# A change to a kernel

A Trainium2 kernel in raw Bass. Each change is traced through the code before it is run; then its result is given, and at the end why.

## The inputs

The reference program's inputs, by name, type and shape:

~~~text
x: float32 [8, 192, 128, 128]
L0_conv_V_w: float32 [192, 192]
L0_conv_V_b: float32 [192]
L0_conv_QK_w: float32 [384, 192]
L0_conv_QK_b: float32 [384]
L0_conv_proj_w: float32 [192, 192]
L0_conv_proj_b: float32 [192]
L0_conv_meta_w1: float32 [2, 256]
L0_conv_meta_b1: float32 [256]
L0_conv_meta_w2: float32 [256, 6]
L0_conv_meta_b2: float32 [6]
L1_conv_merge_w: float32 [192, 192, 1, 1]
L1_conv_merge_b: float32 [192]
~~~

## The kernel

This version passes the check below. Parts that the changes do not touch are left out, as marked.

~~~python
from contextlib import ExitStack
import numpy as np
# ... lines 3 to 8 stand in the diff
C = 192
CA, CB = 128, 64
NH, HD, WS = 6, 32, 8
N = WS * WS
G, CG = 32, 6
EPS = 1e-5
NF = 94
HID = 256
ROWS = 4
STAT = 512
LOAD = 4096
NLOAD = 3
def fourier():
    n = np.arange(WS)
    rows, cols = np.meshgrid(n, n, indexing="ij")
    forward, inverse = [], []
    scale = HD ** -0.5 / N
    for u in range(WS):
        for v in range(WS):
            if (-u % WS, -v % WS) < (u, v):
                continue
            theta = (2 * np.pi / WS * ((u * rows + v * cols) % WS)).ravel()
            c, s = np.cos(theta), np.sin(theta)
            if (-u % WS, -v % WS) == (u, v):
                forward.append(np.round(c))
                inverse.append(scale * np.round(c))
# ... lines 35 to 37 left out
    return np.array(forward).T, np.array(inverse)
def constants(B):
    forward, inverse = fourier()
    fwd = np.zeros((2, N, 2, NF))
    for w in range(2):
        fwd[w, :, w] = forward
    coords = np.stack(np.meshgrid(np.arange(WS), np.arange(WS), indexing="ij")).reshape(2, -1)
    rp = (coords[:, :, None] - coords[:, None, :]).astype(np.float32)
    rp = np.sign(rp) * np.log1p(np.abs(rp))
    channel, group = np.arange(C), np.arange(min(B * G, 128))
    return {
        "fwd": fwd.reshape(128, 2 * NF),
# ... lines 50 to 56 stand in the diff
def program(nc, x, out, w):
    B, _, H, W = x.shape
    assert W == 128 and H % 16 == 0
    NP = H * W // 128
    SPAIRS = W // 16
    UN = 2 * SPAIRS
    NB = NP // UN
    LAST = 3
    PW = W + 2
    NCH = H // ROWS
    CE = ROWS * W
    TG = min(B * G, 128)
    NT = B * G // TG
    NIMG = TG // G
    GS = CG * H * W
# ... lines 72 to 79 stand in the diff
            return ctx.enter_context(nc.semaphore(name))
        plane = (H + 2) * PW
        x1 = sb("x1", [128, max(2 * plane, 3 * N * N + NLOAD * LOAD + GS // STAT * 6)])
        x1a = x1[:, 0:plane].rearrange("p (r c) -> p r c", c=PW)
# ... lines 84 to 100 stand in the diff
        posb = sb("posb", [128, NH, N])
        gst, gsel = sb("gst", [TG, 8]), sb("gsel", [TG, 2, NIMG])
# ... lines 103 to 118 stand in the diff
        bn0 = x1[0:TG, 3 * N * N + NLOAD * LOAD:][:, 0:GS // STAT * 6].rearrange("p (k n) -> p k n", n=6)
        def z(t, k):
            return xs[0:CA if t == 0 else CB, t, 0, k * CE:(k + 1) * CE]
        def res(t, k):
            return xs[0:CA if t == 0 else CB, t, 1, k * CE:(k + 1) * CE]
        b_qk, b_v, b_t, b_o, b_s, b_p = ps("b_qk", 1), ps("b_v", 1), ps("b_t", 2), ps("b_o", 1), ps("b_s", 2), ps("b_p", 1)
        const_in = sem("const_in")
        image_sent = sem("image_sent")
        ld_in = [sem(f"ld_in{k}") for k in range(NLOAD)]
        strip_in = [sem(f"strip_in{k}") for k in range(2)]
        out_sent = [sem(f"out_sent{k}") for k in range(2)]
        sbuf_zero, psum_zero, hid_mm, hid_relu, pos_mm = map(sem, ("sbuf_zero", "psum_zero", "hid_mm", "hid_relu", "pos_mm"))
        ld_read, gsel_done, spread_mm, spread_out = map(sem, ("ld_read", "gsel_done", "spread_mm", "spread_out"))
        dve_chain, var_done, sqrt_done = map(sem, ("dve_chain", "var_done", "sqrt_done"))
# ... lines 133 to 149 stand in the diff
            (pb[:, 0:1], w["projb"][0:CA]), (pb[0:CB, 1:2], w["projb"][CA:C]),
            (mb[:, 0:1], w["mergeb"][0:CA]), (mb[0:CB, 1:2], w["mergeb"][CA:C]),
            (qkvb[:, :], w["qkvb"]), (fwd[:, :, :], w["fwd"].rearrange("p (w f) -> p w f", w=2)),
            (inv[:, :], w["inv"]), (ident[:, :], w["ident"]), (spread[:, :], w["spread"]),
# ... lines 154 to 173 stand in the diff
            for dst, src in loads:
                sp.dma_start(dst, src).then_inc(const_in, 16)
            xg = x.rearrange("b (g c) h w -> (b g) (c h w)", g=G)
            for t in range(NT):
                for c in range(NL):
                    n = t * NL + c
                    if n >= NLOAD:
                        sp.wait_ge(ld_read, n - NLOAD + 1)
                    sp.dma_start(ld[:, n % NLOAD, :], xg[t * TG:(t + 1) * TG, c * LOAD:(c + 1) * LOAD]
                                 ).then_inc(ld_in[n % NLOAD], 16)
            def strip(b, s, k):
                rows = bass.ds(s * WS, WS)
                sp.dma_start(xs[:, 0, k, :].rearrange("p (r c) -> p r c", c=W), x[b, 0:CA, rows, :]
                             ).then_inc(strip_in[k], 16)
                sp.dma_start(xs[0:CB, 1, k, :].rearrange("p (r c) -> p r c", c=W), x[b, CA:C, rows, :]
                             ).then_inc(strip_in[k], 16)
            with sp.Fori(0, B) as b:
                for k in range(2):
                    strip(b, k, k)
                with sp.Fori(1, NB) as d:
                    for k in range(2):
                        sp.wait_ge(x1_done, b * NP + d * UN + ((k + 1) * SPAIRS - UN))
                        strip(b, d * 2 + k, k)
                def send(k, n, q, first):
                    rows = bass.ds(q * ROWS, ROWS)
                    sp.wait_ge(fin_a, n + 1)
                    sp.dma_start(out[b, 0:CA, rows, :], res(0, k).rearrange("p (r c) -> p r c", c=W)
                                 ).then_inc(out_sent[k], 16)
                    sp.wait_ge(fin_b, n + 1)
                    sp.dma_start(out[b, CA:C, rows, :], res(1, k).rearrange("p (r c) -> p r c", c=W)
                                 ).then_inc(out_sent[k], 16)
                chunk_loop(sp, b, send)
                for k in range(2):
                    sp.wait_ge(out_sent[k], b * (16 * NCH) + 16 * NCH)
                sp.sem_inc(image_sent, 1)
        @block.tensor
        def _(pe):
            mm = nc.tensor.matmul
# ... lines 212 to 214 left out
            for k in range(N * N // 512):
                for t in range(2):
                    if k:
                        pe.wait_ge(hid_relu, 2 * k + t - 1)
                    mm(b_t[:, t * 512:(t + 1) * 512], mw1[:, t * 128:(t + 1) * 128],
                       rp[:, k * 512:(k + 1) * 512], start=True, stop=True).then_inc(hid_mm, 1)
            pe.wait_ge(hid_relu, 2 * (N * N // 512))
            for m in range(N):
                for t in range(2):
                    for half in range(2):
                        mm(b_qk[half * N:(half + 1) * N, m * NH:(m + 1) * NH], hid[:, t, m * N:(m + 1) * N],
                           mw2[:, t, :], start=(m == 0 and t == 0), stop=False, skip_group_check=True)
            mm(b_qk[:, 0:N * NH], ones[0:1, :], mb2[:, :], start=False, stop=True,
               skip_group_check=True).then_inc(pos_mm, 1)
            for t in range(NT):
                pe.wait_ge(gsel_done, t + 1)
                rhs = gsel[:, :, :].rearrange("p s i -> p (s i)")
# ... lines 232 to 246 stand in the diff
                    mm(o[:, 0:hi - lo], ones[0:1, :], qkvb[:, lo:hi], start=True, stop=False)
                    mm(o[:, 0:hi - lo], negmean[:, 0, :], wn[:, 0, lo:hi], start=False, stop=False)
                    last = mm(o[:, 0:hi - lo], negmean[0:CB, 1, :], wn[0:CB, 1, lo:hi], start=False, stop=True)
                last.then_inc(bias_mm, 1)
# ... lines 251 to 270 stand in the diff
                            pe.wait_ge(yT_out, g - 2)
                        for t in range(3):
                            last = nc.tensor.transpose(
# ... lines 274 to 282 stand in the diff
                            pe.wait_ge(x1_done, g - 3)
                        ya = yT[:, 0:128].rearrange("p (w r c) -> p r w c", w=2, c=WS)
                        yb = yT[0:CB, 128:256].rearrange("p (w r c) -> p r w c", w=2, c=WS)
                        mm(b_o[:, 0:128], wp[:, 0, 0:CA], ya, start=True, stop=False)
                        mm(b_o[:, 0:128], wp[0:CB, 1, 0:CA], yb, start=False, stop=True)
                        mm(b_o[0:CB, 128:256], wp[:, 0, CA:C], ya, start=True, stop=False)
# ... lines 289 to 300 stand in the diff
                        pe.wait_ge(vbd_dve, g - 1)
                        for t in range(3):
                            p, c = (t % 2) * 64, (t // 2) * 128
                            for win in range(2):
                                last = mm(b_p[p:p + 64, c + win * N:c + (win + 1) * N], vbd[:, (j - 2) % 4, win, t, :],
                                          probsT[:, t, win, :], start=True, stop=True)
                        last.then_inc(y_mm, 1)
# ... lines 308 to 317 stand in the diff
                def channels(weights, field, width):
                    rhs = sm[:, field:field + width, :]
                    mm(b_v[:, 0:width], weights[:, 0, 0:CA], rhs[:, :, 0], start=True, stop=False)
                    mm(b_v[:, 0:width], weights[0:CB, 1, 0:CA], rhs[0:CB, :, 1], start=False, stop=True)
                    mm(b_v[0:CB, 64:64 + width], weights[:, 0, CA:C], rhs[:, :, 0], start=True, stop=False)
                    return mm(b_v[0:CB, 64:64 + width], weights[0:CB, 1, CA:C], rhs[0:CB, :, 1], start=False, stop=True)
                pe.wait_ge(st_mean, b + 1)
                channels(mates, 0, 2).then_inc(mean_mm, 1)
                pe.wait_ge(st_dev, b + 1)
                channels(mates, 4, 1).then_inc(dev_mm, 1)
                pe.wait_ge(norm1_w, b + 1)
                channels(mn, 2, 1).then_inc(mbias_mm, 1)
                def merge(k, n, q, first):
# ... lines 331 to 337 stand in the diff
                    last.then_inc(merge_mm, 1)
                chunk_loop(pe, b, merge)
        @block.vector
        def _(dve):
            V = nc.vector
            V.memset(b_o[:, :], 0.0).then_inc(psum_zero, 1)
            chain = [0, 0]
            def link(ins):
                chain[1] += 1
                ins.then_inc(dve_chain, 1)
                dve.wait_ge(dve_chain, chain[0] + chain[1])
            def rstd(var, sd, r, t, wait):
                link(V.tensor_scalar(var, var, EPS, None, ALU.add))
                V.tensor_copy(t, var).then_inc(var_done, 1)
                dve.wait_ge(sqrt_done, wait)
                link(V.reciprocal(r, sd))
                link(V.tensor_tensor(t, var, r, ALU.mult))
                link(V.tensor_tensor(t, t, r, ALU.mult))
                link(V.tensor_scalar(t, t, -0.5, 1.5, ALU.mult, ALU.add))
                link(V.tensor_tensor(r, r, t, ALU.mult))
            dve.wait_ge(const_in, 16 * len(loads))
            dve.wait_ge(sbuf_zero, 1)
            for t in range(NT):
                for c in range(NL):
                    n = t * NL + c
                    dve.wait_ge(ld_in[n % NLOAD], 16 * (n // NLOAD + 1))
                    for i in range(LOAD // STAT):
                        last = V.bn_stats(bn0[:, c * (LOAD // STAT) + i, :], ld[:, n % NLOAD, i * STAT:(i + 1) * STAT])
                    last.then_inc(ld_read, 1)
                dve.wait_ge(ld_read, (t + 1) * NL)
                link(V.bn_aggr(gst[:, 0:2], bn0[:, :, :].rearrange("p k n -> p (k n)")))
                rstd(gst[:, 1:2], gst[:, 2:3], gst[:, 3:4], gst[:, 4:5], t + 1)
                V.tensor_scalar(gsel[:, 0, :], image[:, :], gst[:, 0:1], None, ALU.mult)
                V.tensor_scalar(gsel[:, 1, :], image[:, :], gst[:, 3:4], None, ALU.mult).then_inc(gsel_done, 1)
# ... lines 372 to 390 stand in the diff
                V.tensor_copy(biases[:, 0:2 * C], b_qk[:, 0:2 * C])
                V.tensor_copy(biases[:, 2 * C:], b_v[:, 0:C]).then_inc(bias_done, 1)
                dve.wait_ge(bias_done, b + 1)
                def stages(j, g, s, on):
                    if on(0):
# ... lines 396 to 402 stand in the diff
                        dve.wait_ge(s_mm, g)
                        V.tensor_tensor(pr.rearrange(order, h=2),
                                        b_s[:, :].rearrange("p (h c) -> p h c", h=2)[:, :, 0:3 * N]
                                        .rearrange("p h (i m) -> p h i m", m=N),
                                        posb[:, :, :].rearrange(order, h=2), ALU.add).then_inc(s_out, 1)
                        dve.wait_ge(s_out, g)
                        V.tensor_reduce(smax[:, (j - 1) % 2, :], pr, AX.X, ALU.max).then_inc(max_done, 1)
                    if on(3):
                        i = j - 3
                        row, col, k = (s + i // SPAIRS) * WS + 1, (i % SPAIRS) * 16, (i % UN) // SPAIRS
                        dve.wait_ge(proj_mm, g - 2)
                        for t, n, xt in ((0, CA, x1a), (1, CB, x1b)):
                            last = V.scalar_tensor_tensor(
                                out=xt[:, bass.ds(row, WS), col + 1:col + 17],
                                in0=b_o[0:n, t * 128:(t + 1) * 128].rearrange("p (r c) -> p r c", c=16),
                                scalar=pb[0:n, t:t + 1],
                                in1=xs[0:n, t, k, :].rearrange("p (r c) -> p r c", c=W)[:, :, col:col + 16],
                                op0=ALU.add, op1=ALU.add)
                        last.then_inc(x1_done, 1)
# ... lines 422 to 433 stand in the diff
                            for half in range(2):
                                V.bn_stats(bn1[0:n, t, bass.ds((s + i // SPAIRS) * 2 + half, 1), :],
                                           xt[:, bass.ds(row + half * ROWS, ROWS), 1:W + 1])
                    if on(1):
                        dve.wait_ge(exp_done, g)
                        V.tensor_reduce(ssum[:, (j - 1) % 2, :], probs[:, (j - 1) % 2, :, :], AX.X, ALU.add
# ... lines 440 to 446 stand in the diff
                    last = V.bn_aggr(sm[0:n, 0:2, t], bn1[0:n, t, :, :].rearrange("p k n -> p (k n)"))
                last.then_inc(st_mean, 1)
                dve.wait_ge(mean_mm, b + 1)
                V.tensor_copy(sm[:, 2:4, 0], b_v[:, 0:2])
                link(V.tensor_copy(sm[0:CB, 2:4, 1], b_v[0:CB, 64:66]))
                link(V.tensor_tensor(sm[:, 4, :], sm[:, 0, :], sm[:, 2, :], ALU.subtract))
                V.tensor_tensor(sm[:, 4, :], sm[:, 4, :], sm[:, 4, :], ALU.mult).then_inc(st_dev, 1)
                dve.wait_ge(dev_mm, b + 1)
                link(V.tensor_tensor(sm[:, 5, 0:1], b_v[:, 0:1], sm[:, 3, 0:1], ALU.add))
                link(V.tensor_tensor(sm[0:CB, 5, 1:2], b_v[0:CB, 64:65], sm[0:CB, 3, 1:2], ALU.add))
                rstd(sm[:, 5, :], sm[:, 6, :], sm[:, 7, :], sm[:, 4, :], b + NT + 1)
                for t, n, xt in ((0, CA, x1a), (1, CB, x1b)):
                    last = V.tensor_scalar(mn[0:n, t, :], wm[0:n, t, :], sm[0:n, 7, t:t + 1], None, ALU.mult)
                    for edge in (0, PW - 1):
                        V.tensor_scalar(xt[:, :, edge], ones[0:n, 0:1].broadcast_to([n, H + 2]), sm[0:n, 2, t:t + 1],
                                        None, ALU.mult)
                    for edge in (0, H + 1):
                        last = V.tensor_scalar(xt[:, edge, 1:PW - 1], ones[0:n, 0:1].broadcast_to([n, W]),
                                               sm[0:n, 2, t:t + 1], None, ALU.mult)
                last.then_inc(norm1_w, 1)
                dve.wait_ge(mbias_mm, b + 1)
                link(V.tensor_tensor(mc[:, 0:1], mb[:, 0:1], b_v[:, 0:1], ALU.subtract))
                link(V.tensor_tensor(mc[0:CB, 1:2], mb[0:CB, 1:2], b_v[0:CB, 64:65], ALU.subtract))
                V.tensor_copy(sm[:, 4, :], mc[:, :]).then_inc(mc_done, 1)
                assert chain[1] - chained == PER_IMAGE
# ... lines 472 to 483 stand in the diff
                        last = V.scalar_tensor_tensor(out=zz[t], in0=xt[:, rows, 1:W + 1], scalar=5.0, in1=zz[t],
                                                      op0=ALU.mult, op1=ALU.subtract)
                    last.then_inc(z_done, 1)
                def result(k, n, q, first):
# ... lines 488 to 497 stand in the diff
                result(0, n0, 0, True)
                with dve.Fori(1, NCH // 2) as d:
                    n, q = b * NCH + d * 2, d * 2
                    stencil(0, n, q, False)
                    result(1, n - 1, q - 1, None)
# ... lines 503 to 509 stand in the diff
            def copy(o, i):
                return A.activation(o, i, ACT.Copy)
            for k in range(N * N // 512):
                for t in range(2):
                    act.wait_ge(hid_mm, 2 * k + t + 1)
                    A.activation(hid[:, t, k * 512:(k + 1) * 512], b_t[:, t * 512:(t + 1) * 512], ACT.Relu,
                                 bias=mb1[:, t:t + 1]).then_inc(hid_relu, 1)
            for t in range(NT):
# ... lines 518 to 535 stand in the diff
                        copy(probsT[:, :, :, :].rearrange("p t w n -> p (t w n)"), b_p[:, 0:NH * N]).then_inc(pT_out, 1)
                    if on(0):
                        for win in range(2):
# ... lines 539 to 545 stand in the diff
                        A.activation(pr, pr, ACT.Exp).then_inc(exp_done, 1)
                    if on(2):
                        act.wait_ge(y_mm, g - 1)
# ... lines 549 to 575 stand in the diff
            with pool.Fori(0, B) as b:
                def stages(j, g, s, on):
                    if on(1):
                        pr = probs[:, (j - 1) % 2, :, :]
                        pool.wait_ge(max_done, g)
                        P.tensor_tensor(pr, pr, smax[:, (j - 1) % 2, :].unsqueeze(2).broadcast_to([128, NH, N]),
                                        ALU.subtract).then_inc(sub_done, 1)
                    if on(1):
# ... lines 584 to 614 stand in the diff
    a = {k: np.asarray(v) for k, v in inputs.items()}
    x = a["x"]
    arrays = {
        "x": x,
        "wqkvT": np.ascontiguousarray(np.concatenate([a["L0_conv_QK_w"], a["L0_conv_V_w"]]).T),
        "qkvb": np.concatenate([a["L0_conv_QK_b"], a["L0_conv_V_b"]])[None],
        "projT": np.ascontiguousarray(a["L0_conv_proj_w"].T),
        "projb": a["L0_conv_proj_b"][:, None],
        "mergeT": np.ascontiguousarray(a["L1_conv_merge_w"][:, :, 0, 0].T),
        "mergeb": a["L1_conv_merge_b"][:, None],
        "w1": a["L0_conv_meta_w1"],
        "b1": np.ascontiguousarray(a["L0_conv_meta_b1"].reshape(-1, 128).T),
        "w2": a["L0_conv_meta_w2"],
        "b2": np.tile(a["L0_conv_meta_b2"], N)[None],
    }
    for name, value in constants(x.shape[0]).items():
        arrays[name] = np.ascontiguousarray(value, dtype=np.float32)
    nc = bacc.Bacc("TRN2", target_bir_lowering=False, num_devices=1)
    w = {name: nc.dram_tensor("in_" + name, value.shape, F32, kind="ExternalInput").ap()
# ... lines 634 to 638 left out
~~~

## The check

Each version is built for the chip and then run in the instruction-level simulator with its race detector on. The run must end, and the outputs must be finite and agree with the reference within bounds. A version can fail by a data race, a semaphore race, a deadlock, NaN or inf, wrong values, a read of memory that it has not written, or a refusal by the build. The simulator fills memory that was never written with NaN and refuses most reads of bytes that still belong to an earlier tile.

## Change 1, to the kernel above

~~~diff
--- before.py
+++ after.py
@@ -3,6 +3,7 @@
 import concourse.bass as bass
 from concourse import mybir
 F32 = mybir.dt.float32
+F32R = mybir.dt.float32r
 ALU = mybir.AluOpType
 ACT = mybir.ActivationFunctionType
 AX = mybir.AxisListType
@@ -50,7 +51,7 @@
         "inv": inverse,
         "rp": rp.transpose(0, 2, 1).reshape(2, N * N),
         "ident": np.eye(128),
-        "spread": group[:, None] % G == channel[None] // CG,
+        "spread": group[:, None] % G == np.concatenate([channel, channel[CA:]])[None] // CG,
         "image": group[:, None] // G == np.arange(len(group) // G)[None],
         "mates": (channel[:, None] // CG == channel[None] // CG) / CG,
     }
@@ -72,8 +73,8 @@
     NL = GS // LOAD
     assert NL % NLOAD == 0 and CE == STAT
     with ExitStack() as ctx:
-        def sb(name, shape):
-            return ctx.enter_context(nc.sbuf_tensor(name, shape, F32))
+        def sb(name, shape, dtype=F32):
+            return ctx.enter_context(nc.sbuf_tensor(name, shape, dtype))
         def ps(name, banks):
             return ctx.enter_context(nc.psum_tensor(name, [128, 512 * banks], F32))
         def sem(name):
@@ -84,17 +85,33 @@
         x1b = x1[0:CB, plane:2 * plane].rearrange("p (r c) -> p r c", c=PW)
         xs = sb("xs", [128, 2, 2, WS * W])
         wq = sb("wq", [128, 2, 3 * C])
-        wn = sb("wn", [128, 2, 3 * C])
+        wnh, wnl = sb("wnh", [128, 2, 3 * C], F32R), sb("wnl", [128, 2, 3 * C], F32R)
         wp = sb("wp", [128, 2, C])
         wm = sb("wm", [128, 2, C])
         mn = sb("mn", [128, 2, C])
         qkvb = sb("qkvb_row", [1, 3 * C])
-        biases = sb("biases", [128, 3 * C])
-        negmean = sb("negmean", [128, 2, 128])
+        shared = sb("shared", [128, 2624])
+        at = [0]
+        def share(*dims):
+            n = int(np.prod(dims))
+            at[0] += n
+            a = shared[:, at[0] - n:at[0]]
+            if len(dims) == 1:
+                return a
+            names = "abcd"[:len(dims)]
+            return a.rearrange(f"p ({' '.join(names)}) -> p {' '.join(names)}", **dict(zip(names, dims)))
+        biases = share(3 * C)
+        qk = share(2 * C)
+        probs = share(2, NH, N)
+        probsT = share(3, 2, N)
+        wn = shared[:, 5 * C:11 * C].rearrange("p (t n) -> p t n", t=2)
+        negmean = share(2, 128)
+        assert at[0] <= 2624
+        diag = shared[:, 0:4 * (ROWS + 1) * (W + 1)].rearrange("p (t k r c) -> p t k r c", t=2, k=2, c=W + 1)
         pb, mb, mc = sb("pb", [128, 2]), sb("mb", [128, 2]), sb("mc", [128, 2])
         fwd, inv = sb("fwd_sb", [128, 2, NF]), sb("inv_sb", [NF, N])
         ident, ones = sb("ident_sb", [128, 128]), sb("ones", [128, 128])
-        spread, image = sb("spread_sb", [TG, C]), sb("image_sb", [TG, NIMG])
+        spread, image = sb("spread_sb", [TG, 256]), sb("image_sb", [TG, NIMG])
         mates = sb("mates_sb", [128, 2, C])
         mw1, mb1 = sb("mw1", [2, HID]), sb("mb1", [128, HID // 128])
         mw2, mb2 = sb("mw2", [128, HID // 128, NH]), sb("mb2", [1, N * NH])
@@ -103,16 +120,14 @@
         st0 = sb("st0", [128, 2, 2, B])
         sm = sb("sm", [128, 8, 2])
         bn1 = sb("bn1", [128, 2, NCH, 6])
-        xw = sb("xw", [128, 2, 4, 128])
-        qk = sb("qk", [128, 2 * C])
-        v = sb("v", [128, 4, 256])
+        xh, xl, xhl = (sb(name, [128, 2, 128], F32R) for name in ("xh", "xl", "xhl"))
+        vt = sb("vt", [N, 2, 3, 2, 2, HD])
         vbd = sb("vbd", [128, 4, 2, 3, 64])
-        qh, prod = sb("qh", [NF, 2, C]), sb("prod", [NF, 2, C])
-        vT, oT, yT = sb("vT", [128, 256]), sb("oT", [128, 256]), sb("yT", [128, 256])
-        probs = sb("probs", [128, 2, NH, N])
+        vT = sb("vT", [128, 3, N])
+        obd = sb("obd", [128, 3, 2, N])
+        yT = sb("yT", [128, 256])
+        qh, prod = sb("qh", [NF, 2, C]), sb("prod", [NF, 3, 2, 2, HD])
         smax, ssum, srec = sb("smax", [128, 2, NH]), sb("ssum", [128, 2, NH]), sb("srec", [128, 2, NH])
-        probsT = sb("probsT", [128, 3, 2, N])
-        ud = sb("ud", [128, 2, CE])
         rp = x1[0:2, 0:N * N]
         hid = x1[:, N * N:3 * N * N].rearrange("p (t n) -> p t n", t=2)
         ld = x1[0:TG, 3 * N * N:3 * N * N + NLOAD * LOAD].rearrange("p (k n) -> p k n", k=NLOAD)
@@ -133,17 +148,18 @@
         norm0_w, bias_mm, bias_done = map(sem, ("norm0_w", "bias_mm", "bias_done"))
         mc_done, st_mean, st_dev, norm1_w, mean_mm, dev_mm, mbias_mm = map(sem, (
             "mc_done", "st_mean", "st_dev", "norm1_w", "mean_mm", "dev_mm", "mbias_mm"))
-        xw_done, s_half, qk_mm, v_mm, t_mm, vT_mm, s_mm, pT_mm, y_mm, proj_mm, o_mm = map(sem, (
-            "xw_done", "s_half", "qk_mm", "v_mm", "t_mm", "vT_mm", "s_mm", "pT_mm", "y_mm", "proj_mm", "o_mm"))
+        qk_mm, v_mm, t_mm, vT_mm, s_mm, pT_mm, y_mm, proj_mm, o_mm = map(sem, (
+            "qk_mm", "v_mm", "t_mm", "vT_mm", "s_mm", "pT_mm", "y_mm", "proj_mm", "o_mm"))
         qk_out, v_out, prod_done, s_out, max_done, sum_done, rec_done, x1_done = map(sem, (
             "qk_out", "v_out", "prod_done", "s_out", "max_done", "sum_done", "rec_done", "x1_done"))
-        qh_out, vT_out, exp_done, pT_out, yT_out, oT_out, vbd_act, vbd_dve = map(sem, (
-            "qh_out", "vT_out", "exp_done", "pT_out", "yT_out", "oT_out", "vbd_act", "vbd_dve"))
+        xh_done, xl_done, xhl_done, qh_out, vT_out, exp_done, pT_out, yT_out, oT_out, vbd_act, vbd_dve = map(sem, (
+            "xh_done", "xl_done", "xhl_done", "qh_out", "vT_out", "exp_done", "pT_out", "yT_out", "oT_out", "vbd_act", "vbd_dve"))
         sub_done, norm_done = map(sem, ("sub_done", "norm_done"))
-        ud_done, lr_done, nb_done, z_done, merge_mm, resb_done, fin_a, fin_b = map(sem, (
-            "ud_done", "lr_done", "nb_done", "z_done", "merge_mm", "resb_done", "fin_a", "fin_b"))
+        diag_done, nb_done, z_done, merge_mm, resb_done, fin_a, fin_b = map(sem, (
+            "diag_done", "nb_done", "z_done", "merge_mm", "resb_done", "fin_a", "fin_b"))
         loads = [
             (wq[:, 0], w["wqkvT"][0:CA]), (wq[0:CB, 1], w["wqkvT"][CA:C]),
+            (wq[CB:128, 1], w["wqkvT"][CA:C]),
             (wp[:, 0], w["projT"][0:CA]), (wp[0:CB, 1], w["projT"][CA:C]),
             (wm[:, 0], w["mergeT"][0:CA]), (wm[0:CB, 1], w["mergeT"][CA:C]),
             (mates[:, 0], w["mates"][0:CA]), (mates[0:CB, 1], w["mates"][CA:C]),
@@ -154,20 +170,28 @@
             (image[:, :], w["image"]), (rp, w["rp"]), (mw1[:, :], w["w1"]), (mb1[:, :], w["b1"]),
             (mw2[:, :, :], w["w2"].rearrange("(t p) h -> p t h", p=128)), (mb2[:, :], w["b2"]),
         ]
-        def pair_loop(eng, b, stages):
+        def pair_loop(eng, b, stages, last=LAST):
             for j in range(UN):
                 stages(j, b * NP + j, 0, lambda lag, j=j: lag <= j)
             with eng.Fori(1, NB) as d:
                 for j in range(UN):
                     stages(j, b * NP + d * UN + j, d * 2, lambda lag: True)
-            for j in range(LAST):
+            for j in range(last):
                 stages(j, b * NP + NP + j, 2 * NB, lambda lag, j=j: lag > j)
+        def ahead(first, stages):
+            def both(j, g, s, on):
+                if on(0):
+                    first(j, g, s, on)
+                stages(j - 1, g - 1, s, lambda lag: on(lag + 1))
+            return both
         def chunk_loop(eng, b, stages):
             for k in range(2):
                 stages(k, b * NCH + k, k, True)
             with eng.Fori(1, NCH // 2) as d:
                 for k in range(2):
                     stages(k, b * NCH + d * 2 + k, d * 2 + k, False)
+        def pixels(t, k, c):
+            return xs[0:CA if t == 0 else CB, t, k, :].rearrange("p (r w c) -> p w r c", r=WS, c=WS)[:, c:c + 2]
         block = ctx.enter_context(nc.Block())
         @block.sync
         def _(sp):
@@ -232,15 +256,7 @@
                 if t:
                     pe.wait_ge(spread_out, t)
                 mm(b_v[:, 0:2 * NIMG], spread[:, 0:CA], rhs, start=True, stop=True)
-                mm(b_v[0:CB, 64:64 + 2 * NIMG], spread[:, CA:C], rhs, start=True, stop=True).then_inc(spread_mm, 1)
-            def scores(heads):
-                for h in heads:
-                    p, o, c = 32 * (h % 4), 128 * (h // 4), (h % 2) * 512 + (h // 2) * N
-                    for win in range(2):
-                        cols = slice(o + win * N, o + (win + 1) * N)
-                        last = mm(b_s[win * N:(win + 1) * N, c:c + N], oT[p:p + HD, cols], vT[p:p + HD, cols],
-                                  start=True, stop=True)
-                return last
+                mm(b_v[:, 64:64 + 2 * NIMG], spread[:, CA:256], rhs, start=True, stop=True).then_inc(spread_mm, 1)
             with pe.Fori(0, B) as b:
                 pe.wait_ge(norm0_w, b + 1)
                 for o, lo, hi in ((b_qk, 0, 2 * C), (b_v, 2 * C, 3 * C)):
@@ -251,20 +267,29 @@
                 pe.wait_ge(bias_done, b + 1)
                 def stages(j, g, s, on):
                     if on(0):
-                        pe.wait_ge(xw_done, g + 1)
-                        xa, xb = xw[:, 0, j % 4, :], xw[0:CB, 1, j % 4, :]
-                        mm(b_qk[:, 0:2 * C], xa, wn[:, 0, 0:2 * C], start=True, stop=False)
-                        mm(b_qk[:, 0:2 * C], xb, wn[0:CB, 1, 0:2 * C], start=False, stop=True).then_inc(qk_mm, 1)
+                        pe.wait_ge(xl_done, g + 1)
+                        pe.wait_ge(xhl_done, g + 1)
+                        e = j % 2
+                        products = [(xh[:, e, :], wnh, 0), (xl[:, e, :], wnh, 0), (xh[:, e, :], wnl, 0),
+                                    (xhl[:, e, :], wnh, 1), (xhl[:, e, :], wnl, 1)]
+                        def project(o, lo, hi):
+                            for n, (xx, ww, t) in enumerate(products):
+                                last = mm(o[:, 0:hi - lo], xx, ww[:, t, lo:hi], start=(n == 0), stop=(n == 4))
+                            return last
+                        project(b_qk, 0, 2 * C).then_inc(qk_mm, 1)
                         if on(1):
                             pe.wait_ge(vT_out, g)
-                        mm(b_v[:, 0:C], xa, wn[:, 0, 2 * C:], start=True, stop=False)
-                        mm(b_v[:, 0:C], xb, wn[0:CB, 1, 2 * C:], start=False, stop=True).then_inc(v_mm, 1)
+                        project(b_v, 2 * C, 3 * C).then_inc(v_mm, 1)
                     if on(1):
                         pe.wait_ge(vT_out, g)
                         pe.wait_ge(oT_out, g)
                         if on(2):
                             pe.wait_ge(s_out, g - 1)
-                        scores((0, 4, 1, 5)).then_inc(s_half, 1)
+                        for h in range(NH):
+                            p, c = (h % 2) * 64, (h % 2) * 512 + (h // 2) * N
+                            last = mm(b_s[:, c:c + N], obd[p:p + 64, h // 2, :, :].rearrange("p w n -> p (w n)"),
+                                      vT[p:p + 64, h // 2, :], start=True, stop=True)
+                        last.then_inc(s_mm, 1)
                     if on(2):
                         pe.wait_ge(norm_done, g - 1)
                         if on(3):
@@ -274,9 +299,6 @@
                                 b_p[:, t * 128:(t + 1) * 128],
                                 probs[:, j % 2, 2 * t:2 * t + 2, :].rearrange("p h m -> p (h m)"), ident[:, :])
                         last.then_inc(pT_mm, 1)
-                    if on(1):
-                        pe.wait_ge(s_half, g)
-                        scores((2, 3)).then_inc(s_mm, 1)
                     if on(3):
                         pe.wait_ge(yT_out, g - 2)
                         if not on(1):
@@ -289,12 +311,15 @@
                         mm(b_o[0:CB, 128:256], wp[0:CB, 1, CA:C], yb, start=False, stop=True).then_inc(proj_mm, 1)
                     if on(0):
                         pe.wait_ge(qk_out, g + 1)
+                        pe.wait_ge(v_out, g + 1)
                         for win in range(2):
                             mm(b_t[0:NF, win * 512:win * 512 + 2 * C], fwd[:, win, :], qk[:, :],
                                start=True, stop=True).then_inc(t_mm, 1)
-                        pe.wait_ge(v_out, g + 1)
-                        nc.tensor.transpose(b_v[:, 256:384], v[:, j % 4, 0:128], ident[:, :])
-                        nc.tensor.transpose(b_v[:, 384:512], v[:, j % 4, 128:256], ident[:, :]).then_inc(vT_mm, 1)
+                        for t in range(3):
+                            last = nc.tensor.transpose(
+                                b_v[:, 256 + t * N:256 + (t + 1) * N],
+                                vt[:, j % 2, t, :, :, :].rearrange("p h w d -> p (h w d)"), ident[0:N, 0:N])
+                        last.then_inc(vT_mm, 1)
                     if on(2):
                         pe.wait_ge(pT_out, g - 1)
                         pe.wait_ge(vbd_act, g - 1)
@@ -308,10 +333,10 @@
                     if on(0):
                         if on(3):
                             pe.wait_ge(x1_done, g - 2)
-                        for win in range(2):
-                            pe.wait_ge(prod_done, g * 2 + win + 1)
-                            mm(b_o[:, win * N:(win + 1) * N], prod[:, win, 0:CA], inv[:, :], start=True, stop=True)
-                            last = mm(b_o[0:CB, 128 + win * N:128 + (win + 1) * N], prod[:, win, CA:C], inv[:, :],
+                        pe.wait_ge(prod_done, g * 2 + 2)
+                        for t in range(3):
+                            last = mm(b_o[:, t * N:(t + 1) * N],
+                                      prod[:, t, :, :, :].rearrange("p h w d -> p (h w d)"), inv[:, :],
                                       start=True, stop=True)
                         last.then_inc(o_mm, 1)
                 pair_loop(pe, b, stages)
@@ -331,7 +356,7 @@
                     pe.wait_ge(z_done, n + 1)
                     if not first:
                         pe.wait_ge(fin_a, n - 1)
-                        pe.wait_ge(resb_done, n - 1)
+                        pe.wait_ge(fin_b, n - 1)
                     for o, lo, hi in ((b_t[:, k * 512:k * 512 + CE], 0, CA), (b_s[0:CB, k * 512:k * 512 + CE], CA, C)):
                         mm(o, mn[:, 0, lo:hi], z(0, k), start=True, stop=False)
                         last = mm(o, mn[0:CB, 1, lo:hi], z(1, k), start=False, stop=True)
@@ -372,19 +397,22 @@
                 dve.wait_ge(spread_mm, t + 1)
                 to = st0[:, :, :, t * NIMG:(t + 1) * NIMG]
                 V.tensor_copy(to[:, 0], b_v[:, 0:2 * NIMG].rearrange("p (s i) -> p s i", s=2))
-                link(V.tensor_copy(to[0:CB, 1], b_v[0:CB, 64:64 + 2 * NIMG].rearrange("p (s i) -> p s i", s=2)))
+                link(V.tensor_copy(to[:, 1], b_v[:, 64:64 + 2 * NIMG].rearrange("p (s i) -> p s i", s=2)))
                 if t + 1 < NT:
                     V.tensor_copy(gst[:, 7:8], gst[:, 0:1]).then_inc(spread_out, 1)
             dve.wait_ge(pos_mm, 1)
             link(V.tensor_copy(posb[:, :, :], b_qk[:, 0:N * NH].rearrange("p (m h) -> p h m", h=NH)))
             chained = chain[1]
             with dve.Fori(0, B) as b:
-                PER_IMAGE = 13
+                PER_IMAGE = 15
                 chain[0], chain[1] = b * PER_IMAGE, chained
-                for t, n in ((0, CA), (1, CB)):
-                    V.tensor_scalar(wn[0:n, t, :], wq[0:n, t, :], st0[0:n, t, 1, bass.ds(b, 1)], None, ALU.mult)
-                for t, n in ((0, CA), (1, CB)):
-                    last = V.tensor_scalar(negmean[0:n, t, :], ones[0:n, :], st0[0:n, t, 0, bass.ds(b, 1)], -1.0,
+                for t in range(2):
+                    last = V.tensor_scalar(wn[:, t, :], wq[:, t, :], st0[:, t, 1, bass.ds(b, 1)], None, ALU.mult)
+                link(last)
+                link(V.tensor_copy(wnh[:, :, :], wn))
+                V.tensor_tensor(wnl[:, :, :], wn, wnh[:, :, :].bitcast(F32), ALU.subtract)
+                for t in range(2):
+                    last = V.tensor_scalar(negmean[:, t, :], ones[:, :], st0[:, t, 0, bass.ds(b, 1)], -1.0,
                                            ALU.mult, ALU.mult)
                 last.then_inc(norm0_w, 1)
                 dve.wait_ge(bias_mm, b + 1)
@@ -396,7 +424,12 @@
                         dve.wait_ge(qk_mm, g + 1)
                         V.tensor_tensor(qk[:, :], b_qk[:, 0:2 * C], biases[:, 0:2 * C], ALU.add).then_inc(qk_out, 1)
                         dve.wait_ge(v_mm, g + 1)
-                        V.tensor_tensor(v[:, j % 4, 0:C], b_v[:, 0:C], biases[:, 2 * C:], ALU.add).then_inc(v_out, 1)
+                        for win in range(2):
+                            rows = slice(win * N, (win + 1) * N)
+                            last = V.tensor_tensor(vt[:, j % 2, :, :, win, :].rearrange("p t h d -> p (t h) d"),
+                                                   b_v[rows, 0:C].rearrange("p (h d) -> p h d", d=HD),
+                                                   biases[rows, 2 * C:].rearrange("p (h d) -> p h d", d=HD), ALU.add)
+                        last.then_inc(v_out, 1)
                     if on(1):
                         pr = probs[:, (j - 1) % 2, :, :]
                         order = "p (i h) m -> p h i m"
@@ -422,12 +455,13 @@
                     if on(0):
                         for win in range(2):
                             dve.wait_ge(qh_out, g * 2 + win + 1)
-                            V.tensor_tensor(prod[:, win, :], qh[:, win, :], b_t[0:NF, win * 512 + C:win * 512 + 2 * C],
-                                            ALU.mult).then_inc(prod_done, 1)
-                        vv = v[:, j % 4, 0:C].rearrange("p (t h d) -> p t h d", h=2, d=HD)
+                            V.tensor_tensor(prod[:, :, :, win, :].rearrange("p t h d -> p (t h) d"),
+                                            qh[:, win, :].rearrange("p (h d) -> p h d", d=HD),
+                                            b_t[0:NF, win * 512 + C:win * 512 + 2 * C]
+                                            .rearrange("p (h d) -> p h d", d=HD), ALU.mult).then_inc(prod_done, 1)
                         dve.wait_ge(v_out, g + 1)
-                        V.tensor_copy(vbd[0:64, j % 4, 0, :, 0:HD], vv[0:64, :, 0, :])
-                        V.tensor_copy(vbd[64:128, j % 4, 1, :, HD:], vv[64:128, :, 1, :]).then_inc(vbd_dve, 1)
+                        V.tensor_copy(vbd[0:N, j % 4, :, :, 0:HD],
+                                      vt[:, j % 2, :, 0, :, :].rearrange("p t w d -> p w t d")).then_inc(vbd_dve, 1)
                     if on(3) and (j - 3) % SPAIRS == SPAIRS - 1:
                         dve.wait_ge(x1_done, g - 2)
                         for t, n, xt in ((0, CA, x1a), (1, CB, x1b)):
@@ -440,7 +474,14 @@
                                         ).then_inc(sum_done, 1)
                         dve.wait_ge(sum_done, g)
                         V.reciprocal(srec[:, (j - 1) % 2, :], ssum[:, (j - 1) % 2, :]).then_inc(rec_done, 1)
-                pair_loop(dve, b, stages)
+                def second_part(j, g, s, on):
+                    k, c = j // SPAIRS, (j % SPAIRS) * 2
+                    dve.wait_ge(xh_done, g + 1)
+                    V.tensor_tensor(xhl[CB:128, j % 2, :].rearrange("p (w r c) -> p w r c", w=2, c=WS),
+                                    pixels(1, k, c),
+                                    xhl[0:CB, j % 2, :].bitcast(F32).rearrange("p (w r c) -> p w r c", w=2, c=WS),
+                                    ALU.subtract).then_inc(xhl_done, 1)
+                pair_loop(dve, b, ahead(second_part, stages), LAST + 1)
                 link(V.memset(sm[:, 7, :], 0.0))
                 V.memset(sm[:, 6, :], 0.0)
                 for t, n in ((0, CA), (1, CB)):
@@ -472,12 +513,10 @@
                 def stencil(k, n, q, first):
                     rows = bass.ds(q * ROWS + 1, ROWS)
                     zz = [z(t, k).rearrange("p (r c) -> p r c", c=W) for t in range(2)]
-                    for t, xt in ((0, x1a), (1, x1b)):
-                        V.tensor_tensor(zz[t], xt[:, rows, 0:W], xt[:, rows, 2:W + 2], ALU.add).then_inc(lr_done, 1)
-                    dve.wait_ge(ud_done, n + 1)
-                    dve.wait_ge(lr_done, n * 2 + 2)
-                    for t in range(2):
-                        last = V.tensor_tensor(z(t, k), z(t, k), ud[0:CA if t == 0 else CB, t, :], ALU.add)
+                    dve.wait_ge(diag_done, n + 1)
+                    for t, m in ((0, CA), (1, CB)):
+                        dg = diag[0:m, t, k, :, :]
+                        last = V.tensor_tensor(zz[t], dg[:, 0:ROWS, 0:W], dg[:, 1:, 1:], ALU.add)
                     last.then_inc(nb_done, 1)
                     dve.wait_ge(nb_done, n + 1)
                     for t, xt in ((0, x1a), (1, x1b)):
@@ -488,10 +527,12 @@
                     dve.wait_ge(merge_mm, n + 1)
                     if not first:
                         dve.wait_ge(out_sent[k], n * 16 - k * 16)
-                    V.scalar_tensor_tensor(
-                        out=res(0, k).rearrange("p (r c) -> p r c", c=W),
-                        in0=b_t[:, k * 512:k * 512 + CE].rearrange("p (r c) -> p r c", c=W), scalar=mc[:, 0:1],
-                        in1=x1a[:, bass.ds(q * ROWS + 1, ROWS), 1:W + 1], op0=ALU.add, op1=ALU.add).then_inc(fin_a, 1)
+                    for t, m, xt, o in ((0, CA, x1a, b_t), (1, CB, x1b, b_s)):
+                        V.scalar_tensor_tensor(
+                            out=res(t, k).rearrange("p (r c) -> p r c", c=W),
+                            in0=o[0:m, k * 512:k * 512 + CE].rearrange("p (r c) -> p r c", c=W),
+                            scalar=mc[0:m, t:t + 1], in1=xt[:, bass.ds(q * ROWS + 1, ROWS), 1:W + 1],
+                            op0=ALU.add, op1=ALU.add).then_inc(fin_a if t == 0 else fin_b, 1)
                 n0 = b * NCH
                 stencil(0, n0, 0, True)
                 stencil(1, n0 + 1, 1, True)
@@ -503,7 +544,6 @@
                     stencil(1, n + 1, q + 1, False)
                     result(0, n, q, False)
                 result(1, n0 + NCH - 1, NCH - 1, False)
-                dve.wait_ge(fin_b, n0 + NCH)
         @block.scalar
         def _(act):
             A = nc.scalar
@@ -518,18 +558,16 @@
                 act.wait_ge(var_done, t + 1)
                 A.activation(gst[:, 2:3], gst[:, 1:2], ACT.Sqrt).then_inc(sqrt_done, 1)
             with act.Fori(0, B) as b:
-                def order_and_stages(j, g, s, on):
-                    if on(0):
-                        k, c = j // SPAIRS, (j % SPAIRS) * 2
-                        if j % SPAIRS == 0:
-                            act.wait_ge(strip_in[k], b * (NB * 32) + s * 16 + 32)
-                        if on(4):
-                            act.wait_ge(v_mm, g - 3)
-                        for t, n in ((0, CA), (1, CB)):
-                            last = copy(xw[0:n, t, j % 4, :].rearrange("p (w r c) -> p w r c", w=2, c=WS),
-                                        xs[0:n, t, k, :].rearrange("p (r w c) -> p w r c", r=WS, c=WS)[:, c:c + 2])
-                        last.then_inc(xw_done, 1)
-                    stages(j - 1, g - 1, s, lambda lag: on(lag + 1))
+                def first_part(j, g, s, on):
+                    k, c = j // SPAIRS, (j % SPAIRS) * 2
+                    if j % SPAIRS == 0:
+                        act.wait_ge(strip_in[k], b * (NB * 32) + s * 16 + 32)
+                    if on(2):
+                        act.wait_ge(v_mm, g - 1)
+                    for t, o in ((0, xh), (1, xhl)):
+                        last = copy(o[0:CA if t == 0 else CB, j % 2, :].rearrange("p (w r c) -> p w r c", w=2, c=WS),
+                                    pixels(t, k, c))
+                    last.then_inc(xh_done, 1)
                 def stages(j, g, s, on):
                     if on(2):
                         act.wait_ge(pT_mm, g - 1)
@@ -539,7 +577,7 @@
                             act.wait_ge(t_mm, g * 2 + win + 1)
                             copy(qh[:, win, :], b_t[0:NF, win * 512:win * 512 + C]).then_inc(qh_out, 1)
                         act.wait_ge(vT_mm, g + 1)
-                        copy(vT[:, :], b_v[:, 256:512]).then_inc(vT_out, 1)
+                        copy(vT[:, :, :].rearrange("p t m -> p (t m)"), b_v[:, 256:256 + 3 * N]).then_inc(vT_out, 1)
                     if on(1):
                         act.wait_ge(sub_done, g)
                         pr = probs[:, (j - 1) % 2, :, :].rearrange("p h m -> p (h m)")
@@ -549,27 +587,21 @@
                         copy(yT[:, :], b_p[:, 0:256]).then_inc(yT_out, 1)
                     if on(0):
                         act.wait_ge(o_mm, g + 1)
-                        copy(oT[:, :], b_o[:, 0:256]).then_inc(oT_out, 1)
-                        vv = v[:, j % 4, 0:C].rearrange("p (t h d) -> p t h d", h=2, d=HD)
-                        copy(vbd[64:128, j % 4, 0, :, HD:], vv[0:64, :, 1, :])
-                        copy(vbd[0:64, j % 4, 1, :, 0:HD], vv[64:128, :, 0, :]).then_inc(vbd_act, 1)
-                pair_loop(act, b, order_and_stages)
+                        for p in range(0, 128, HD):
+                            last = copy(obd[p:p + HD, :, p // HD % 2, :],
+                                        b_o[p:p + HD, 0:3 * N].rearrange("p (t n) -> p t n", n=N))
+                        last.then_inc(oT_out, 1)
+                        copy(vbd[N:128, j % 4, :, :, HD:], vt[:, j % 2, :, 1, :, :].rearrange("p t w d -> p w t d")
+                             ).then_inc(vbd_act, 1)
+                pair_loop(act, b, ahead(first_part, stages), LAST + 1)
                 act.wait_ge(var_done, b + NT + 1)
                 A.activation(sm[:, 6, :], sm[:, 5, :], ACT.Sqrt).then_inc(sqrt_done, 1)
-                def result(k, n, q, first):
-                    act.wait_ge(merge_mm, n + 1)
-                    if not first:
-                        act.wait_ge(out_sent[k], n * 16 - k * 16)
-                    A.activation(res(1, k), b_s[0:CB, k * 512:k * 512 + CE], ACT.Identity,
-                                 bias=mc[0:CB, 1:2]).then_inc(resb_done, 1)
-                act.wait_ge(mc_done, b + 1)
-                chunk_loop(act, b, result)
         @block.gpsimd
         def _(pool):
             P = nc.gpsimd
             pool.wait_ge(const_in, 16 * len(loads))
             P.memset(ones[:, :], 1.0)
-            P.memset(v[:, :, :], 0.0)
+            P.memset(obd[:, :, :, :], 0.0)
             P.memset(mc[:, :], 0.0)
             P.memset(sm[:, :, :], 0.0)
             P.memset(vbd[:, :, :, :, :], 0.0).then_inc(sbuf_zero, 1)
@@ -584,31 +616,22 @@
                         pool.wait_ge(rec_done, g)
                         P.tensor_tensor(pr, pr, srec[:, (j - 1) % 2, :].unsqueeze(2).broadcast_to([128, NH, N]),
                                         ALU.mult).then_inc(norm_done, 1)
-                pair_loop(pool, b, stages)
+                def second_part(j, g, s, on):
+                    k, c = j // SPAIRS, (j % SPAIRS) * 2
+                    pool.wait_ge(xh_done, g + 1)
+                    P.tensor_tensor(xl[:, j % 2, :].rearrange("p (w r c) -> p w r c", w=2, c=WS), pixels(0, k, c),
+                                    xh[:, j % 2, :].bitcast(F32).rearrange("p (w r c) -> p w r c", w=2, c=WS),
+                                    ALU.subtract).then_inc(xl_done, 1)
+                pair_loop(pool, b, ahead(second_part, stages), LAST + 1)
                 pool.wait_ge(norm1_w, b + 1)
-                def updown(k, n, q, first):
-                    if not first or k:
-                        pool.wait_ge(nb_done, n)
+                def diagonals(k, n, q, first):
+                    if not first:
+                        pool.wait_ge(nb_done, n - 1)
                     for t, m, xt in ((0, CA, x1a), (1, CB, x1b)):
-                        last = P.tensor_tensor(ud[0:m, t, :].rearrange("p (r c) -> p r c", c=W),
-                                               xt[:, bass.ds(q * ROWS, ROWS), 1:W + 1],
-                                               xt[:, bass.ds(q * ROWS + 2, ROWS), 1:W + 1], ALU.add)
-                    last.then_inc(ud_done, 1)
-                def result(k, n, q):
-                    pool.wait_ge(resb_done, n + 1)
-                    r = res(1, k).rearrange("p (r c) -> p r c", c=W)
-                    P.tensor_tensor(r, r, x1b[:, bass.ds(q * ROWS + 1, ROWS), 1:W + 1], ALU.add).then_inc(fin_b, 1)
-                n0 = b * NCH
-                updown(0, n0, 0, True)
-                updown(1, n0 + 1, 1, True)
-                result(0, n0, 0)
-                with pool.Fori(1, NCH // 2) as d:
-                    n, q = b * NCH + d * 2, d * 2
-                    updown(0, n, q, False)
-                    result(1, n - 1, q - 1)
-                    updown(1, n + 1, q + 1, False)
-                    result(0, n, q)
-                result(1, n0 + NCH - 1, NCH - 1)
+                        last = P.tensor_tensor(diag[0:m, t, k, :, :], xt[:, bass.ds(q * ROWS + 1, ROWS + 1), 0:W + 1],
+                                               xt[:, bass.ds(q * ROWS, ROWS + 1), 1:W + 2], ALU.add)
+                    last.then_inc(diag_done, 1)
+                chunk_loop(pool, b, diagonals)
 def kernel(**inputs):
     import concourse.bacc as bacc
     from concourse.bass_utils import run_bass_kernel_spmd
~~~

### Trace

1. Hunks in order.
 - F32R is added.
 - `spread` constant widens to 256 columns.
 - `sb` takes a dtype.
 - `wnh`/`wnl` are new. `shared` holds biases, qk, probs, probsT, wn, negmean and diag.
 - xh/xl/xhl, vt and obd replace xw, v, oT; vT and prod change layout; ud goes.
 - Semaphores are renamed, one more weight load is added, `pair_loop` gains `last`, and `ahead` and `pixels` are added.
 - PE: spread, projection, scores, transposes, o product and merge waits.
 - DVE: weight split, vt, prod, vbd, second_part, stencil, result.
 - ACT: first_part, obd; its result goes.
 - Pool: second_part, diagonals.

2. Space. Old floats per partition among changed buffers: wn 1152, biases 576, negmean 256, spread 192, xw 1024, qk 384, v 1024, prod 384, vT+oT+yT 768, probs 768, probsT 384, ud 1024 = 7936. New: wnh+wnl 2304, shared 2624, spread 256, xh/xl/xhl 768, vt 768, vT 192, obd 384, yT 256, prod 384 = 7936. Growth is zero bytes.

3. Overlay ranges in `shared`: biases 0:576, qk 576:960, probs 960:1728, probsT 1728:2112, negmean 2112:2368. wn is 960:2112, diag 4·5·129 = 2580 ≤ 2624. Does wn collide with probs? PE reads wn only for the bias. DVE waits `bias_mm` before `bias_done`, and probs and probsT are written only in the pair loop after that. Projections read wnh/wnl, separate memory.

4. Does diag collide with anything live? Pool writes it after `norm1_w`, which DVE raises after `mean_mm` and `dev_mm`; these follow every pair-loop matmul on PE, whose matmuls complete in order. Biases are read by DVE itself. In the next image DVE writes wn over diag; its own diag reads finished, as it waited `nb_done`, and Pool's writes were seen through `diag_done`. That order holds.

5. Weight split. `link(last)` follows both wn writes, `link(V.tensor_copy(wnh...` precedes the wnl subtraction. The chain count: the tail has 1 memset, 1 copy, 1 subtract, 2 adds, 6 in rstd and 2 for mc, that is 13; two new links make 15 = PER_IMAGE. Rows 64:128 of `wq[:,1]` come from the new load, and `len(loads)` counts it. st0 rows 64:128 for t=1 come from `spread[:, CA:256]`, channels 128..191 twice, 128 output partitions; all are written before use.

6. Projection algebra. t=0: xh·wh + xl·wh + xh·wl. t=1: xhl holds the high part in rows 0:64 and the residual in 64:128, and the weights are duplicated, so xhl·wnh + xhl·wnl gives all four terms. The dropped xl·wl is tiny. Both operands of each matmul are F32R, written as F32R by ACT, Pool or DVE. start at n=0, stop at n=4.

7. Slots of xh, xhl, xl are j%2. ACT at pair g waits `v_mm, g - 1`, so pair g-2 was projected. PE had waited xl_done and xhl_done for that pair, so Pool's and DVE's reads are done too. First trips, g = 0 and 1, need no wait within an image; in a later image strip_in follows the sends. UN = 16 keeps parity. Do Pool and DVE read xs without waiting strip_in? They wait `xh_done, g + 1`, after ACT waited it. Strip reload waits x1_done, which lies behind both reads.

8. DVE now runs `stages(j - 1, g - 1, s, ...)`. With j-1 = -1 in the Fori at d=1: i = -4, strip 2 + (-1) = 1, col = 4·16 = 64, k = 12//8 = 1; pair 12 is indeed strip 1, column 64. Slots -1%4 = 3 and -1%2 = 1 match pair 15. Prologue j=0: lags ≤ -1, nothing. Epilogue of 4: j=0 gives stage -1 with all lags, j=3 gives stage 2 with lag 3 only. The last bn_stats falls at stage 2, i=-1, strip 2NB-1. All pairs are covered.

9. Can the lead deadlock? ACT first(g) follows ACT stages(g-2), which needs PE stage g-2, DVE stages(g-2) and Pool stages(g-2). Pool's second(g-1) precedes the latter and needs ACT first(g-1), already issued before ACT stages(g-2). DVE second(g-1) likewise. PE stage g-1 needs only those for its first projection. No cycle is found.

10. v path. vt[token, slot, t, h, win, d] from b_v rows of each window; the second window reads PSUM and biases at partition 64 and writes at 0. Only one input is SBUF, so the two-quadrant warning does not arise; second_part has both SBUF inputs at 0. Transposing [64,128] with ident[0:64,0:64] gives rows (h w d), columns 256..447 of b_v. v_out is waited before it, vT_out before the next b_v projection.

11. vt reuse at g+2: is ACT's vbd copy of pair g finished? DVE waits v_mm of g+2. PE issued that after `vT_out` ≥ g+2, ACT's copy for pair g+1, later in the strict FIFO than vbd of g. PE's transpose of g is earlier too. vbd quadrants match: rows 0:64 with columns 0:32 for h=0, rows 64:128 with 32: for h=1, rest memset.

12. Scores. prod[:, t] as stationary gives b_o[(h w d), t·64+n]. ACT places rows p in `p // HD % 2`: 0,1,0,1 = w. obd's other block is zero from Pool's memset before sbuf_zero. K=64 over (w d), M=(w n): window w sees only its own v. Head c offsets equal those the s add reads. Rows 0 go to bank 0, rows 64 to bank 1, so the skill's "PSUM — Partial Sum Buffer" hazard of different row tiles in one bank is avoided. s_half had one waiter, also removed.

13. b_o: 192 columns on 128 partitions, all written. proj at stage g follows `oT_out, g`; o_mm waits x1_done g-2. prod both windows are awaited by g·2+2, in time with DVE's two increments. qh and b_t stay protected by that wait.

14. Stencil. diag[r,c] = x[r+1,c] + x[r,c+1]. diag[i,j] is left+up; diag[i+1,j+1] is down+right. With H=128 (H/4 chunks), q=31 touches rows up to 129 = H+1; columns end at 129 < 130. Corners are written by the edge ops before norm1_w. Reuse: Pool waits nb_done n-1, meaning chunk n-2 was consumed.

15. Result. b_t and b_s bank k are rewritten after fin_a and fin_b ≥ n-1, chunk n-2. DVE waits out_sent: n=n0+2, k=0 needs n0·16+32, exactly two DMAs; n=n0+1, k=1 needs n0·16, already met. z slot k is rewritten after result of n-2 waited merge_mm. mc was linked before DVE reads it. ACT's and Pool's old results and the final fin_b wait vanish together; resb_done has no printed waiter left.

16. Weighing. No printed line yields a fault. Lines 472 onward between mc_done and the stencil are partly omitted, and nothing is assumed of them. The Trainium skill does not say what limits F32R operands carry, which is the residual build risk. The riskiest new access is Pool's write of diag over `shared`, closed by `pool.wait_ge(norm1_w, b + 1)`; vt reuse is closed by `pe.wait_ge(vT_out, g)`. The forecast is a pass.

Verdict before the run: it passes the check (chance of passing: 84 in 100).

### Result

The version passed the check.

## Why change 1 passed

A near version was refused by the build:

~~~text
AssertionError: ran out of SBUF while allocating tensor qh (dt.float32[94, 2, 192]); need 1536B, have 96B (base=229248, top=229344)
  line 659, in kernel: program(nc, w["x"], out, w)
  line 129, in program: qh, prod = sb("qh", [NF, 2, C]), sb("prod", [NF, 3, 2, 2, HD])
  line 77, in sb: return ctx.enter_context(nc.sbuf_tensor(name, shape, dtype))
~~~

From that version to this one:

~~~diff
--- before.py
+++ after.py
@@ -91,5 +91,5 @@
         mn = sb("mn", [128, 2, C])
         qkvb = sb("qkvb_row", [1, 3 * C])
-        shared = sb("shared", [128, 3520])
+        shared = sb("shared", [128, 2624])
         at = [0]
         def share(*dims):
@@ -101,11 +101,11 @@
             names = "abcd"[:len(dims)]
             return a.rearrange(f"p ({' '.join(names)}) -> p {' '.join(names)}", **dict(zip(names, dims)))
-        wn = share(2, 3 * C)
         biases = share(3 * C)
         qk = share(2 * C)
         probs = share(2, NH, N)
         probsT = share(3, 2, N)
+        wn = shared[:, 5 * C:11 * C].rearrange("p (t n) -> p t n", t=2)
         negmean = share(2, 128)
-        assert at[0] <= 3520
+        assert at[0] <= 2624
         diag = shared[:, 0:4 * (ROWS + 1) * (W + 1)].rearrange("p (t k r c) -> p t k r c", t=2, k=2, c=W + 1)
         pb, mb, mc = sb("pb", [128, 2]), sb("mb", [128, 2]), sb("mc", [128, 2])
@@ -312,8 +312,8 @@
                     if on(0):
                         pe.wait_ge(qk_out, g + 1)
+                        pe.wait_ge(v_out, g + 1)
                         for win in range(2):
                             mm(b_t[0:NF, win * 512:win * 512 + 2 * C], fwd[:, win, :], qk[:, :],
                                start=True, stop=True).then_inc(t_mm, 1)
-                        pe.wait_ge(v_out, g + 1)
                         for t in range(3):
                             last = nc.tensor.transpose(
~~~

The easiest break was space. The near version gave `wn` its own range in `shared`: 1152+576+384+768+384+256 = 3520 floats. The build then stopped at `qh`, "need 1536B, have 96B". This version has 2624 floats, which is 896 floats or 3584 B less. `qh` therefore finds 96+3584 = 3680 B (padding aside), while `qh`, `prod` and the three softmax rows need 1536+1536+144 = 3216 B. Against the passing kernel the changed buffers sum to 7936 floats on both sides.

The saving puts `wn` at 960:2112, exactly over `probs` and `probsT`. That is sound because the PE reads `wn` only in the bias matmuls. DVE waits `bias_mm` before it raises `bias_done`, the PE starts the pair loop only after `bias_done`, and every write of `probs` and `probsT` depends on pair-loop matmuls. The projections use `wnh` and `wnl`. `diag` (2580 floats) starts after `pool.wait_ge(norm1_w, b + 1)`, behind `mean_mm` and `dev_mm`.

The deciding rule, SBUF capacity, comes from the message. The overlay orders come from the code. The moved `v_out` wait adds no space and still precedes the transposes. What a run without the ordering waits would do: not run.

On a chip. No chip run of this version is shown, and a pass in the simulator leaves that open.

The trace in hindsight. The forecast was right. Step 2 decided the space question: both lists recount to 7936 floats. Steps 3 and 4 closed the overlay that makes this fit, and steps 5 and 8 hold on recount: 13 chained links plus two, and pair 12 at strip 1, column 64. One statement is false, without effect on the forecast: step 16 calls the lines from 472 between `mc_done` and the stencil partly omitted, while the diff prints all of lines 472 to 483, and the stencil starts directly after the `PER_IMAGE` assert. Step 14 took H=128; its bound H+1 holds for the general H. Step 16 also left the F32R operand limits open; the result settles that the build accepts them here and that the values stay within bounds.

To carry over. When buffers are laid over one another to pay for new ones, add up all changed allocations against the passing version, then find for each shared range the wait that puts the last reader of the old contents before the first writer of the new.
